# A change to a kernel

A Trainium2 kernel in Tile for eight cores. Each change is traced through the code before it is run; then its result is given, and at the end why.

## The inputs

From the reference program:

~~~python
kernel_name = 'mk_seq_postln_d1_jaxref_r4_3b8f8a'
~~~

The reference program's inputs, by name, type and shape, before any split over the cores:

~~~text
L0_attn_hidden_states: bfloat16 [8, 512, 512]
L0_attn_in_proj_w: bfloat16 [2048, 512]
L0_attn_conv_w: bfloat16 [1024, 4]
L0_attn_conv_b: bfloat16 [1024]
L0_attn_x_proj_w: bfloat16 [64, 1024]
L0_attn_dt_proj_w: bfloat16 [1024, 32]
L0_attn_dt_proj_b: bfloat16 [1024]
L0_attn_A_log: bfloat16 [1024, 16]
L0_attn_D: bfloat16 [1024]
L0_attn_out_proj_w: bfloat16 [512, 1024]
L0_ffn_gate_w: bfloat16 [8, 512]
L0_ffn_expert_w: bfloat16 [8, 512, 512]
L0_ffn_expert_b: bfloat16 [8, 512]
~~~

## The kernel

This version passes the check below.

~~~python
from concourse import mybir
import concourse.bass as bass
F32 = mybir.dt.float32
BF = mybir.dt.bfloat16
FH = mybir.dt.float16
AF = mybir.ActivationFunctionType
ALU = mybir.AluOpType
AX = ("core_a", "core_b", "hbm")
T = 128
NCH = 4
M = 8
NS = 16
NG = NCH * M * 4
VS = 1.0 / 64
NPE = 8
def input_shard_spec():
    return {
        "L0_attn_hidden_states": (AX, None, None),
        "L0_ffn_expert_w": (AX, None, None),
        "L0_attn_out_proj_w": (None, AX),
    }
def kernel(tc, ins, outs):
    nc = tc.nc
    PS = bass.MemoryType.PSUM
    g = {k.split("_", 2)[2] if k.startswith("L0_attn") or k.startswith("L0_ffn") else k: v for k, v in ins.items()}
    hid, w_in, conv_w, conv_b = g["hidden_states"], g["in_proj_w"], g["conv_w"], g["conv_b"]
    w_x, w_dt, b_dt, A_log, D_, w_o = g["x_proj_w"], g["dt_proj_w"], g["dt_proj_b"], g["A_log"], g["D"], g["out_proj_w"]
    gate_w, ew, eb = g["gate_w"], g["expert_w"], g["expert_b"]
    out = outs[0]
    groups = [list(range(8))]
    NPM = 4
    from contextlib import ExitStack
    with ExitStack() as st:
        pool = lambda name, bufs, **k: st.enter_context(tc.tile_pool(name=name, bufs=bufs, **k))
        cst = pool("cst", 1)
        stg = pool("stg", 2)
        wk = pool("wk", 2)
        wk1 = pool("wk1", 1)
        wk3 = pool("wk3", 3)
        dr = pool("dr", 2, space=bass.MemoryType.DRAM)
        pA = pool("pA", 1, space=PS)
        pB = pool("pB", 7 - 1 - NPM, space=PS)
        pY = pool("pY", 1, space=PS)
        pM = pool("pM", NPM, space=PS)
        st.enter_context(tc.manual_schedule(engines=None))
        x_sb = cst.tile([128, NCH, 512], BF, name="x_sb")
        ident = cst.tile([128, 128], BF, name="ident")
        identh = cst.tile([128, 128], FH, name="identh")
        ones = cst.tile([128, T], BF, name="ones")
        cw16 = cst.tile([128, M, 5], BF, name="cw16")
        cw = cst.tile([128, M, 5], F32, name="cw")
        smallw = wk3.tile([128, 2048], BF, name="h")
        xpn = smallw[:, 0:1024]
        dtn = smallw[:, 1024:2048].rearrange("p (m k) -> p m k", m=M)
        al = cst.tile([128, M, NS], BF, name="al")
        A32 = cst.tile([128, M, NS], F32, name="A32")
        D16 = cst.tile([128, M], BF, name="D16")
        gwn = wk3.tile([128, 512], BF, name="te")
        ebp = cst.tile([128, 512], BF, name="ebp")
        negm = cst.tile([128, 512], BF, name="negm")
        eps1 = cst.tile([128, 1], F32, name="eps1")
        bias1 = cst.tile([128, 1], F32, name="bias1")
        g16 = cst.tile([128, 128], BF, name="g16")
        wT = cst.tile([128, 4, 1024], BF, name="wT")
        wTz = cst.tile([128, 8, 512], BF, name="wTz")
        wall = cst.tile([128, 8, 5, 512], BF, name="wall")
        Dw = cst.tile([128, M, 5, 128], BF, name="Dw")
        DA = cst.tile([128, M, NPE, 128], BF, name="DA")
        DD = cst.tile([128, M, 128], BF, name="DD")
        xpT = cst.tile([128, M, 128], BF, name="xpT")
        dtT = cst.tile([128, 1024], BF, name="dtT")
        gwT = cst.tile([128, 4, 128], BF, name="gwT")
        xin = cst.tile([128, M, 3 + T], FH, name="xin")
        hl = cst.tile([128, M, NS], BF, name="hl")
        NDA = 8
        dAb = [cst.tile([128, 4, T], F32, name=f"dA{i}") for i in range(NDA)]
        wxs = stg.tile([128, 8, 512], BF, name="stg")
        wzs = stg.tile([128, 8, 512], BF, name="stg")
        nc.sync.dma_start(out=x_sb[:, 0, :], in_=hid[0, 0:128, :])
        def ld_wx(i):
            nc.sync.dma_start(out=wxs[:, 2 * i:2 * i + 2, :], in_=w_in[256 * i:256 * i + 256, :].rearrange("(m p) k -> p m k", p=128))
        pid = nc.scalar.partition_id()
        nc.scalar.dma_start(out=wzs[:, 0, :], in_=w_in[bass.ds(pid * 128 + 1024, 128), :])
        ld_wx(0)
        nc.sync.dma_start(out=cw16[:, :, 0:4], in_=conv_w[:, :].rearrange("(m p) k -> p m k", p=128))
        nc.sync.dma_start(out=cw16[:, :, 4:5], in_=conv_b[:].rearrange("(m p o) -> p m o", p=128, o=1))
        ld_wx(1)
        ld_wx(2)
        nc.sync.dma_start(out=al[:], in_=A_log[:, :].rearrange("(m p) n -> p m n", p=128))
        ld_wx(3)
        nc.gpsimd.memset(ident[:], 1.0)
        nc.gpsimd.affine_select(out=ident[:], in_=ident[:], pattern=[[-1, 128]], compare_op=ALU.is_equal, fill=0.0, base=0, channel_multiplier=1)
        nc.gpsimd.memset(eps1[:], 1e-5)
        nc.gpsimd.memset(bias1[:], 1.0)
        nc.gpsimd.affine_select(out=bias1[:], in_=bias1[:], pattern=[[0, 1]], compare_op=ALU.is_equal, fill=0.0, base=-32, channel_multiplier=1)
        nc.vector.memset(smallw[:], 0.0)
        nc.vector.memset(ones[:], 1.0)
        nc.vector.memset(negm[:], -1.0 / 512)
        nc.vector.memset(gwn[:], 0.0)
        nc.vector.memset(ebp[:], 0.0)
        nc.vector.memset(g16[:], 0.0)
        for i in range(NDA):
            nc.vector.memset(dAb[i][:, :, 0:1], 0.0)
        nc.sync.dma_start(out=xpn[0:32, :], in_=w_x[0:32, :])
        nc.sync.dma_start(out=xpn[64:80, :], in_=w_x[48:64, :])
        nc.sync.dma_start(out=xpn[96:112, :], in_=w_x[32:48, :])
        nc.sync.dma_start(out=dtn[:, :, 0:32], in_=w_dt[:, :].rearrange("(m p) k -> p m k", p=128))
        nc.sync.dma_start(out=dtn[:, :, 32:33], in_=b_dt[:].rearrange("(m p o) -> p m o", p=128, o=1))
        nc.sync.dma_start(out=D16[:], in_=D_[:].rearrange("(m p) -> p m", p=128))
        nc.sync.dma_start(out=x_sb[:, 1:4, :], in_=hid[0, 128:512, :].rearrange("(c p) k -> p c k", p=128))
        nc.sync.dma_start(out=gwn[0:8, :], in_=gate_w[:, :])
        alt = [0]
        only = {"p": None}
        def pmt(dt=F32, shape=(4, 128)):
            if only["p"]:
                p, nm = only["p"]
                return p.tile([128, *shape], dt, name=nm)
            if wide[0]:
                alt[0] = (alt[0] + 1) % 7
                p, nm = [(pM, "pm"), (pB, "pb"), (pM, "pm"), (pA, "pa"), (pM, "pm"), (pB, "pb"), (pM, "pm")][alt[0]]
                return p.tile([128, *shape], dt, name=nm)
            return pM.tile([128, *shape], dt, name="pm")
        wide = [True]
        def acopy(d, s):
            nc.scalar.copy(d, s)
        def vcopy(d, s):
            nc.vector.tensor_copy(d, s)
        def transpose4(dst, srcs, ev, dt=BF):
            p = pmt(dt)
            for j, s in enumerate(srcs):
                nc.tensor.transpose(p[:, j, :], s, (ident if dt == BF else identh)[:])
            ev(dst, p[:])
        def load_exp_ln(sid=6):
            nc.scalar.add_instruction(mybir.InstLoadActFuncSet(name=nc.get_next_instruction_name(), act_func_set_id=sid, engine=mybir.EngineType.Activation))
        def prep_w(m, ev):
            transpose4(wT[:, :, m * 128:(m + 1) * 128], [wxs[:, m, kt * 128:(kt + 1) * 128] for kt in range(4)], ev)
        def prep_wz():
            transpose4(wzs[:, 1, :].rearrange("p (a o) -> p a o", a=4), [wzs[:, 0, kt * 128:(kt + 1) * 128] for kt in range(4)], vcopy)
            with tc.collective(replica_groups=groups, shared_outs=[wTz[:]], sems=1) as cc:
                (recv,) = cc.sems
                inc = cc.remote_dma_broadcast_einops(wTz[:], wzs[:, 1, :], remote_sem=recv, repeat="R p f -> S p R f")
                cc.wait_inc(recv, inc, acquire=[wTz[:]])
        def prep_Dw(hf):
            for m, k in [(m, k) for m in range(hf * 4, hf * 4 + 4) for k in range(4)] + [(m, 4) for m in range(hf * 4, hf * 4 + 4)]:
                if True:
                    nc.vector.tensor_scalar(out=Dw[:, m, k, :], in0=ident[:], scalar1=cw[:, m, k:k + 1], scalar2=None, op0=ALU.mult)
        def prep_Dw_p(sl):
            n = sl.stop - sl.start
            nc.gpsimd.tensor_tensor(out=Dw[:, sl], in0=ident[:].unsqueeze(1).unsqueeze(1).to_broadcast([128, n, 5, 128]),
                                    in1=cw16[:, sl].unsqueeze(3).to_broadcast([128, n, 5, 128]), op=ALU.mult)
        def prep_xpT(hf, ev):
            transpose4(xpT[:, hf * 4:hf * 4 + 4, :], [xpn[:, (hf * 4 + j) * 128:(hf * 4 + j + 1) * 128] for j in range(4)], ev)
        def prep_dtT(hf, ev):
            transpose4(dtT[:, hf * 512:(hf + 1) * 512].rearrange("p (j d) -> p j d", j=4), [dtn[:, hf * 4 + j, :] for j in range(4)], ev)
        def prep_DA_v(m):
            for i in range(NPE):
                n = i + 4 * (i // 4)
                nc.vector.tensor_scalar(out=DA[:, m, i, :], in0=ident[:], scalar1=A32[:, m, n:n + 1], scalar2=None, op0=ALU.mult)
        def prep_DA_p(m):
            for i in range(2):
                nc.gpsimd.tensor_tensor(out=DA[:, m, 4 * i:4 * i + 4, :], in0=ident[:].unsqueeze(1).to_broadcast([128, 4, 128]),
                                        in1=A32[:, m, 8 * i:8 * i + 4].unsqueeze(2).to_broadcast([128, 4, 128]), op=ALU.mult)
        def prep_DD():
            nc.gpsimd.tensor_tensor(out=DD[:], in0=ident[:].unsqueeze(1).to_broadcast([128, M, 128]),
                                    in1=D16[:].unsqueeze(2).to_broadcast([128, M, 128]), op=ALU.mult)
        own = {}
        def own_load():
            own["n"] = stg.tile([128, 8, 512], BF, name="stg")
            nc.sync.dma_start(out=own["n"][:, 0:4, :], in_=ew[0].rearrange("(a p) k -> p a k", p=128))
            nc.sync.dma_start(out=own["n"][:, 4, :].rearrange("p (a k) -> p a k", a=4), in_=w_o[:, :].rearrange("(a p) k -> p a k", p=128))
            nc.sync.dma_start(out=ebp[0:8, :], in_=eb[:, :])
            own["t"] = stg.tile([128, 8, 512], BF, name="stg")
        def own_T(i):
            n, t = own["n"], own["t"]
            if i < 4:
                srcs = [n[:, a, i * 128:(i + 1) * 128] for a in range(4)]
            else:
                srcs = [n[:, 4, a * 128:(a + 1) * 128] for a in range(4)]
            if i < 4:
                transpose4(t[:, i, :].rearrange("p (a o) -> p a o", a=4), srcs, vcopy)
            else:
                p = pmt()
                for a in range(4):
                    nc.tensor.matmul(p[:].rearrange("p a o -> p (a o)"), srcs[a], negm[:], start=(a == 0), stop=False)
                for a in range(4):
                    nc.tensor.matmul(p[:, a, :], srcs[a], ident[:], start=False, stop=(a == 3))
                vcopy(t[:, i, :].bitcast(FH).rearrange("p (a o) -> p a o", a=4), p[:])
        def own_send():
            with tc.collective(replica_groups=groups, shared_outs=[wall[:]], sems=1) as cc:
                (recv,) = cc.sems
                inc = cc.remote_dma_broadcast_einops(wall[:], own["t"][:, 0:5, :], remote_sem=recv, repeat="R p a f -> S p R a f")
                cc.wait_inc(recv, inc, acquire=[wall[:]])
        def prep_gate():
            transpose4(gwT[:], [gwn[:, kt * 128:(kt + 1) * 128] for kt in range(4)], vcopy)
        S = [dict() for _ in range(NCH)]
        def pro_xT(c, ev=acopy):
            s = S[c]
            s["xT"] = wk.tile([128, 4, T], BF, name="xT")
            transpose4(s["xT"][:], [x_sb[:, c, kt * 128:(kt + 1) * 128] for kt in range(4)], ev)
            s["xin"] = xin
            if c == 0:
                nc.gpsimd.memset(xin[:, :, 0:3], 0.0)
            else:
                nc.gpsimd.tensor_copy(xin[:, :, 0:3], xin[:, :, T:T + 3])
        def mm_w(c, p, j, m):
            for kt in range(4):
                w = wT[:, kt, m * 128:(m + 1) * 128] if m < 8 else wTz[:, m - 8, kt * 128:(kt + 1) * 128]
                nc.tensor.matmul(p[:, j, :], w, S[c]["xT"][:, kt, :], start=(kt == 0), stop=(kt == 3))
        def pro_in(c, i, ev=acopy):
            s = S[c]
            hf, j = i // 4, i % 4
            if j == 0:
                s["pin"] = pmt()
            mm_w(c, s["pin"], j, i)
            if j == 3:
                ev(s["xin"][:, hf * 4:hf * 4 + 4, 3:3 + T], s["pin"][:])
        def pro_conv(c, m):
            s = S[c]
            hf, j = m // 4, m % 4
            if j == 0:
                s["pc", hf] = pmt()
            p = s["pc", hf]
            for k in range(4):
                nc.tensor.matmul(p[:, j, :], Dw[:, m, k, :], s["xin"][:, m, k:k + T], start=(k == 0), stop=False)
            nc.tensor.matmul(p[:, j, :], Dw[:, m, 4, :], ones[:], start=False, stop=True)
        def pro_z(c, i):
            s = S[c]
            hf, j = i // 4, i % 4
            if j == 0:
                s["pz", hf] = pmt()
            mm_w(c, s["pz", hf], j, 8 + i)
            if i == 0:
                s["sz"] = wk.tile([128, M, T], FH, name="sz")
            if j == 3:
                acopy(s["sz"][:, hf * 4:hf * 4 + 4, :], s["pz", hf][:])
        def silu_x(c, hf):
            s = S[c]
            if hf == 0:
                s["xc"] = wk.tile([128, M, T], FH, name="xc")
            nc.scalar.activation(s["xc"][:, hf * 4:hf * 4 + 4, :], s["pc", hf][:], AF.Silu)
        def silu_z(c):
            sz = S[c]["sz"]
            nc.scalar.activation(sz[:], sz[:], AF.Silu)
        def pro_silu(c):
            silu_x(c, 0)
            silu_x(c, 1)
            silu_z(c)
            if c == 1:
                silu_z(0)
                S[0]["zdone"] = G
            load_exp_ln()
        def pro_xp(c):
            s = S[c]
            xc = s["xc"]
            p = pmt(F32, (512,))
            s["pxp"] = p
            for m in range(M):
                nc.tensor.matmul(p[:, 0:T], xpT[:, m, :], xc[:, m, :], start=(m == 0), stop=(m == M - 1))
        def pro_xp2(c):
            s = S[c]
            xc, p = s["xc"], s["pxp"]
            for m in range(M):
                nc.tensor.matmul(p[:, T:T + NS], xc[:, m, :], xpT[:, m, 96:112], start=(m == 0), stop=(m == M - 1))
            s["dtC"] = wk.tile([128, T], BF, name="dtC")
            s["BT"] = wk.tile([128, NS], F32, name="BT")
            if c == 0:
                nc.vector.tensor_scalar(out=s["dtC"][:], in0=p[:, 0:T], scalar1=bias1[:], scalar2=None, op0=ALU.add)
                nc.vector.tensor_copy(s["BT"][:], p[:, T:T + NS])
            else:
                nc.scalar.activation(s["dtC"][:], p[:, 0:T], AF.Identity, bias=bias1[:])
                nc.scalar.copy(s["BT"][:], p[:, T:T + NS])
            cd = dr.tile([NS, T], BF, name="cd")
            nc.sync.dma_start(out=cd[:], in_=s["dtC"][64:80, :])
            s["Cb"] = wk.tile([128, NS, T], BF, name="Cb")
            nc.sync.dma_start(out=s["Cb"][:], in_=cd[:].partition_broadcast(128))
        def pro_Bd(c, q):
            s = S[c]
            if q == 0:
                s["Bd"] = wk.tile([128, NS, T], BF, name="Bd")
            s["nBd"] = q + 1
            if c == 0:
                for n in range(4 * q, 4 * q + 4):
                    nc.vector.tensor_scalar(out=s["Bd"][:, n, :], in0=ident[:], scalar1=s["BT"][:, n:n + 1], scalar2=None, op0=ALU.mult)
            else:
                nc.gpsimd.tensor_tensor(out=s["Bd"][:, 4 * q:4 * q + 4, :], in0=ident[:].unsqueeze(1).to_broadcast([128, 4, 128]),
                                        in1=s["BT"][:, 4 * q:4 * q + 4].unsqueeze(2).to_broadcast([128, 4, 128]), op=ALU.mult)
        def pro_dt(c, hf):
            s = S[c]
            if hf == 0:
                s["dl"] = wk.tile([128, M, T], BF, name="dl")
            p = pmt()
            for j in range(4):
                m = hf * 4 + j
                nc.tensor.matmul(p[:, j, :], dtT[:, m * 128:(m + 1) * 128], s["dtC"][:], start=True, stop=True)
            a = wk.tile([128, 4, T], F32, name="spa")
            nc.scalar.activation(a[:], p[:], AF.Abs)
            nc.scalar.activation(a[:], a[:], AF.Exp, scale=-1.0)
            nc.scalar.activation(a[:], a[:], AF.Ln, bias=1.0)
            s["spp", hf] = (p, a)
        def pro_sp(c, hf):
            s = S[c]
            p, a = s["spp", hf]
            sl = slice(hf * 4, hf * 4 + 4)
            nc.vector.scalar_tensor_tensor(out=s["dl"][:, sl, :], in0=p[:], scalar=0.0, in1=a[:], op0=ALU.max, op1=ALU.add)
            u = wk.tile([128, 4, T], BF, name="u")
            nc.vector.tensor_tensor(out=u[:], in0=s["dl"][:, sl, :], in1=s["xc"][:, sl, :], op=ALU.mult)
            s["u", hf] = u
            if hf == 1:
                s["uready"] = True
        def pro_u(c, hf):
            s = S[c]
            if hf == 0:
                s["uT"] = wk.tile([128, 1024], BF, name="uT")
            transpose4(s["uT"][:, hf * 512:(hf + 1) * 512].rearrange("p (j d) -> p j d", j=4), [s["u", hf][:, j, :] for j in range(4)], acopy)
        def pro_da0(c):
            s = S[c]
            e = wk1.tile([128, M, NS], F32, name="e0")
            nc.gpsimd.tensor_tensor(out=e[:], in0=A32[:], in1=s["dl"][:, :, 0:1].to_broadcast([128, M, NS]), op=ALU.mult)
            s["e0"] = e
        def pro_da0b(c):
            s = S[c]
            e = s["e0"]
            s["da0"] = wk1.tile([128, M, NS], F32, name="da0")
            nc.scalar.activation(s["da0"][:], e[:], AF.Exp)
        gt = {}
        def on_pe(G):
            return G % 4 == 0 or (G % 4 == 2 and G < 3 * 32)
        def g_pa(G):
            c, m, q = G // 32, (G // 4) % 8, G % 4
            s = S[c]
            pa = pA.tile([128, 4, T], F32, name="pa")
            for j in range(4):
                nc.tensor.matmul(pa[:, j, :], DA[:, m, 2 * q + j, :], s["dl"][:, m, :], start=True, stop=True)
            s["pa", m, q] = pa
        def g_exp(G):
            c, m, q = G // 32, (G // 4) % 8, G % 4
            dA = dAb[G % NDA]
            if on_pe(G):
                nc.scalar.activation(dA[:, :, 1:], S[c]["pa", m, q][:, :, 1:], AF.Exp)
            else:
                for j in range(4):
                    n = 4 * q + j
                    nc.scalar.activation(dA[:, j, 1:], S[c]["dl"][:, m, 1:], AF.Exp, scale=A32[:, m, n:n + 1])
        def g_pb(G):
            c, m, q = G // 32, (G // 4) % 8, G % 4
            s = S[c]
            pb = pB.tile([128, 4, T], F32, name="pb")
            nc.tensor.matmul(pb[:].rearrange("p a t -> p (a t)"), s["uT"][:, m * 128:(m + 1) * 128],
                             s["Bd"][:, 4 * q:4 * q + 4, :].rearrange("p a t -> p (a t)"), start=True, stop=(c == 0))
            if c > 0:
                nc.tensor.matmul(pb[:, :, 0], ident[:], gt[c, m][:, 4 * q:4 * q + 4], start=False, stop=True)
            s["pb", m, q] = pb
        def g_gt(c, m):
            if 0 < c < NCH:
                gt[c, m] = wk3.tile([128, NS], BF, name="gt")
                nc.gpsimd.tensor_tensor(out=gt[c, m][:], in0=S[c]["da0"][:, m, :], in1=hl[:, m, :], op=ALU.mult)
        def g_scan(G):
            c, m, q = G // 32, (G // 4) % 8, G % 4
            s = S[c]
            if q == 0:
                s["h", m] = wk3.tile([128, NS, T], BF, name="h")
            nc.vector.tensor_tensor_scan(s["h", m][:, 4 * q:4 * q + 4, :].rearrange("p a t -> p (a t)"),
                                         dAb[G % NDA][:].rearrange("p a t -> p (a t)"), s["pb", m, q][:].rearrange("p a t -> p (a t)"),
                                         0.0, ALU.mult, ALU.add)
        def g_prod(G):
            c, m, q = G // 32, (G // 4) % 8, G % 4
            s = S[c]
            h = s["h", m]
            if G >= NG - 2:
                if G == NG - 2:
                    s["pr", m, 3] = wk3.tile([128, 8, T], BF, name="pr")
                eng, sl = (nc.gpsimd, slice(0, 4)) if G == NG - 2 else (nc.vector, slice(4, 8))
                eng.tensor_tensor(out=s["pr", m, 3][:, sl, :], in0=h[:, 4 * q:4 * q + 4, :], in1=s["Cb"][:, 4 * q:4 * q + 4, :], op=ALU.mult)
                return
            pr = wk3.tile([128, 8, T], BF, name="pr")
            k = 4 * (q - 1)
            nc.gpsimd.tensor_tensor(out=pr[:], in0=h[:, k:k + 8, :], in1=s["Cb"][:, k:k + 8, :], op=ALU.mult)
            s["pr", m, q] = pr
            if c == NCH - 1 and q == 3:
                nc.gpsimd.tensor_tensor(out=pr[:, 0:4, :], in0=pr[:, 0:4, :], in1=pr[:, 4:8, :], op=ALU.add)
            if q == 3 and c + 1 < NCH:
                nc.gpsimd.tensor_copy(hl[:, m, :], h[:, :, T - 1])
        def g_py(G, half):
            c, m, q = G // 32, (G // 4) % 8, G % 4
            s = S[c]
            if q == 1 and half == 0:
                s["py", m] = py4[:, m % 4, :] if G < NG - 4 else pB.tile([128, 4, T], F32, name="pb")[:, 0, :]
            py = s["py", m]
            if q == 1 and half == 0:
                nc.tensor.matmul(py, DD[:, m, :], s["xc"][:, m, :], start=True, stop=False)
            n = 2 if c == NCH - 1 and q == 3 and G < NG - 1 else 4
            for j in range(n * half, n * half + n):
                nc.tensor.matmul(py, ident[:], s["pr", m, q][:, j, :], start=False, stop=(q == 3 and j == 2 * n - 1))
        def g_gate(c, m):
            s = S[c]
            s[f"g{m}"] = True
            if m == 0:
                s["yg"] = wk.tile([128, M, T], BF, name="yg")
            nc.vector.tensor_tensor(out=s["yg"][:, m, :], in0=s["py", m], in1=s["sz"][:, m, :], op=ALU.mult)
        def ln_stats(src, tail=False):
            st6 = wk1.tile([128, 6], F32, name="st6")
            mv = wk.tile([128, 2], F32, name="mv")
            rs = wk.tile([128, 2], F32, name="rs")
            nc.vector.bn_stats(st6[:], src)
            nc.vector.bn_aggr(mv[:], st6[:])
            if not tail:
                nc.vector.tensor_scalar(out=rs[:, 1:2], in0=mv[:, 0:1], scalar1=-1.0, scalar2=None, op0=ALU.mult)
            return rs, mv
        def ln_scale(rsmv):
            rs, mv = rsmv
            nc.scalar.activation(rs[:, 0:1], mv[:, 1:2], AF.Ln, bias=eps1[:])
            nc.scalar.activation(rs[:, 0:1], rs[:, 0:1], AF.Exp, scale=-0.5)
        def ln_apply(dst, src, rsmv, tail=False):
            rs, mv = rsmv
            if tail != 2:
                ln_scale(rsmv)
            if tail == 1:
                nc.vector.tensor_scalar(out=dst, in0=src, scalar1=mv[:, 0:1], scalar2=rs[:, 0:1], op0=ALU.subtract, op1=ALU.mult)
                return
            nc.scalar.activation(rs[:, 1:2], rs[:, 1:2], AF.Copy, scale=rs[:, 0:1])
            nc.scalar.activation(dst, src, AF.Identity, bias=rs[:, 1:2], scale=rs[:, 0:1])
        def epi_out(c, i):
            s = S[c]
            if i == 0:
                s["po"] = pmt(F32, (512,))
                nc.tensor.matmul(s["po"][:], ident[:], x_sb[:, c, :], start=True, stop=False)
            for m in ((0, 1), (2, 3, 4), (5, 6, 7), (5,), (6,), (7,))[i]:
                nc.tensor.matmul(s["po"][:], s["yg"][:, m, :], wall[:, m, 4, :].bitcast(FH), start=False, stop=(m == M - 1))
        def epi_vT(c, ms):
            s = S[c]
            if not ms:
                s["vT"] = pA.tile([128, 4, T], F32, name="pa")
                nc.tensor.matmul(s["vT"][:], negm[:, 0:128], s["xs"][:, 0:1, :].to_broadcast([128, 4, T]), start=True, stop=False)
            for kt in range(4):
                if not ms:
                    nc.tensor.matmul(s["vT"][:, kt, :], ident[:], s["xT"][:, kt, :], start=False, stop=False)
                for m in ms:
                    nc.tensor.matmul(s["vT"][:, kt, :], wall[:, m, 4, kt * 128:(kt + 1) * 128].bitcast(FH), s["yg"][:, m, :], start=False, stop=(m == M - 1 and kt == 3))
        def epi_xs(c):
            s = S[c]
            xs = s["xs"] = wk1.tile([128, 2, T], FH, name="xs")
            nc.gpsimd.tensor_tensor(out=xs[:], in0=s["xT"][:, 0:2, :], in1=s["xT"][:, 2:4, :], op=ALU.add)
            nc.gpsimd.tensor_tensor(out=xs[:, 0, :], in0=xs[:, 0, :], in1=xs[:, 1, :], op=ALU.add)
        def epi_vTc(c):
            s = S[c]
            s["x1T"] = wk.tile([128, 4, T], FH, name="x1T")
            nc.scalar.activation(s["x1T"][:], s["vT"][:], AF.Copy, scale=VS)
        def epi_rsv(c):
            s = S[c]
            s["rsv"] = wk1.tile([128, 1], F32, name="rsv")
            nc.vector.tensor_scalar(out=s["rsv"][:], in0=s["rs1"][0][:, 0:1], scalar1=1.0 / VS, scalar2=None, op0=ALU.mult)
        def epi_ln1(c):
            s = S[c]
            s["rs1"] = ln_stats(s["po"][:])
            if c == NCH - 1:
                ln_scale(s["rs1"])
        def epi_ln1b(c):
            s = S[c]
            s["x1"] = wk.tile([128, 512], FH, name="x1")
            ln_apply(s["x1"][:], s["po"][:], s["rs1"], 2 if c == NCH - 1 else 0)
        def epi_x1T(c):
            s = S[c]
            s["x1T"] = wk.tile([128, 4, T], FH, name="x1T")
            transpose4(s["x1T"][:], [s["x1"][:, kt * 128:(kt + 1) * 128] for kt in range(4)], acopy, FH)
        def epi_gate1(c):
            s = S[c]
            p = pmt(F32, (512,))
            for kt in range(4):
                nc.tensor.matmul(p[:, 0:8], s["x1T"][:, kt, :], gwT[:, kt, 0:8], start=(kt == 0), stop=(kt == 3))
            s["plg"] = p
        def epi_gate1b(c):
            s = S[c]
            p = s["plg"]
            lg = wk1.tile([128, 8], F32, name="lg")
            nc.vector.tensor_copy(lg[:], p[:, 0:8])
            t8 = wk1.tile([128, 8], F32, name="t8")
            nc.vector.max(t8[:], lg[:])
            nm = wk1.tile([128, 1], F32, name="nm")
            if c == NCH - 1:
                epi_rsv(c)
            rv = S[c].get("rsv")
            if rv is None:
                nc.vector.tensor_scalar(out=nm[:], in0=t8[:, 0:1], scalar1=-1.0, scalar2=None, op0=ALU.mult)
            else:
                nc.vector.tensor_scalar(out=nm[:], in0=t8[:, 0:1], scalar1=rv[:], scalar2=-1.0, op0=ALU.mult, op1=ALU.mult)
            e8 = wk1.tile([128, 8], F32, name="e8")
            s["gate"] = (lg, t8, e8, nm)
        def epi_gate1c(c):
            lg, t8, e8, nm = S[c]["gate"]
            rv = S[c].get("rsv")
            nc.scalar.activation(e8[:], lg[:], AF.Exp, bias=nm[:], scale=1.0 if rv is None else rv[:])
        def epi_gate2(c):
            s = S[c]
            lg, t8, e8, nm = s["gate"]
            ge = wk.tile([128, 8], F32, name="ge")
            sm = wk1.tile([128, 1], F32, name="sm")
            nc.vector.scalar_tensor_tensor(out=ge[:], in0=lg[:], scalar=t8[:, 1:2], in1=e8[:], op0=ALU.is_ge, op1=ALU.mult, accum_out=sm[:])
            nc.vector.reciprocal(sm[:], sm[:])
            nc.vector.tensor_scalar(out=ge[:], in0=ge[:], scalar1=sm[:], scalar2=None, op0=ALU.mult)
            s["ge"] = s["gs"] = ge
            if "rsv" in s:
                s["gs"] = wk1.tile([128, 8], F32, name="gs")
                nc.vector.tensor_scalar(out=s["gs"][:], in0=ge[:], scalar1=s["rsv"][:], scalar2=None, op0=ALU.mult)
            nc.vector.tensor_copy(g16[:, 0:8], ge[:])
        def epi_gate3(c):
            s = S[c]
            pt = pmt(BF)
            nc.tensor.transpose(pt[:, 0, :], g16[:], ident[:])
            s["gT"] = wk1.tile([128, 128], BF, name="gT")
            nc.scalar.copy(s["gT"][:], pt[:, 0, :])
        def epi_moe_mm(c, e, half=None):
            s = S[c]
            if half != 1:
                s["pe", e] = pmt(F32, (512,))
            for kt in (range(4) if half is None else range(2 * half, 2 * half + 2)):
                nc.tensor.matmul(s["pe", e][:], s["x1T"][:, kt, :], wall[:, e, kt, :], start=(kt == 0), stop=(kt == 3))
        def epi_moe_ev(c, e):
            s = S[c]
            if e in DVE_E[c]:
                if e == DVE_E[c][0]:
                    s["acc"] = wk1.tile([128, 512], FH, name="acc")
                nc.vector.scalar_tensor_tensor(out=s["acc"][:], in0=s["pe", e][:], scalar=s["gs"][:, e:e + 1],
                                               in1=(s["x1"] if e == DVE_E[c][0] else s["acc"])[:], op0=ALU.mult, op1=ALU.add)
            else:
                te = wk3.tile([128, 512], BF, name="te")
                nc.scalar.activation(te[:], s["pe", e][:], AF.Copy, scale=s["gs"][:, e:e + 1])
                s["te", e] = te
        def acc_h(c, w, x, h=(0, 1), **k):
            for i in h:
                nc.tensor.matmul(S[c]["pfh"][i], w, x[:, 256 * i:256 * i + 256], start=k.get("start", False), stop=k.get("stop", False))
        def epi_moe_pf(c, alone=False):
            s = S[c]
            if c == NCH - 1:
                s["pfh"] = [pmt(F32, (512,))[:, 0:256], pY.tile([128, 4, T], F32, name="py4")[:].rearrange("p a t -> p (a t)")[:, 0:256]]
                acc_h(c, s["gT"][:], ebp, start=True)
                return
            s["pf"] = pmt(F32, (512,))
            nc.tensor.matmul(s["pf"][:], s["gT"][:], ebp[:], start=True, stop=alone)
        def epi_moe_acc(c, e):
            s = S[c]
            if e == 7:
                nc.tensor.matmul(s["pf"][:], identh[:], s["acc"][:], start=False, stop=True)
            elif e not in DVE_E[c] and c == NCH - 1:
                acc_h(c, ident[:], s["te", e])
            elif e not in DVE_E[c]:
                nc.tensor.matmul(s["pf"][:], ident[:], s["te", e][:], start=False, stop=False)
        def epi_fin(c):
            s = S[c]
            s["rs2"] = ln_stats(s["pf"][:], c == NCH - 1)
        def epi_finb(c):
            s = S[c]
            rs = s["rs2"]
            s["res"] = wk1.tile([128, 512], BF, name="res")
            ln_apply(s["res"][:], s["pf"][:], rs, c == NCH - 1)
        def epi_send(c):
            s = S[c]
            ev = stg.tile([128, 8, 512], BF, name="stg")
            with tc.collective(replica_groups=groups, shared_outs=[ev[:]], sems=1) as cc:
                (recv,) = cc.sems
                inc = cc.remote_dma_broadcast_einops(ev[:], s["res"][:], remote_sem=recv, repeat="R p f -> S p R f")
                cc.wait_inc(recv, inc, acquire=[ev[:]])
            s["ev"] = ev
        def epi_store(c):
            nc.sync.dma_start(out=out[:, c * 128:(c + 1) * 128, :].rearrange("r p f -> p r f"), in_=S[c]["ev"][:])
        def fin_last(c):
            s = S[c]
            st = wk1.tile([128, 2, 6], F32, name="st2")
            mv = wk.tile([128, 2], F32, name="mv")
            rs = wk.tile([128, 2], F32, name="rs")
            for i in range(2):
                nc.vector.bn_stats(st[:, i, :], s["pfh"][i])
            nc.vector.bn_aggr(mv[:], st[:])
            ln_scale((rs, mv))
            ev = [wk.tile([128, NS, T], BF, name="Bd") for i in range(2)]
            ev = [e[:].rearrange("p (r a) t -> p r (a t)", r=8) for e in ev]
            res = [wk1.tile([128, 256], BF, name=f"res{i}") for i in range(2)]
            for i in range(2):
                nc.vector.tensor_scalar(out=res[i][:], in0=s["pfh"][i], scalar1=mv[:, 0:1], scalar2=rs[:, 0:1], op0=ALU.subtract, op1=ALU.mult)
            with tc.collective(replica_groups=groups, shared_outs=ev, sems=2) as cc:
                inc = [cc.remote_dma_broadcast_einops(ev[i], res[i][:], remote_sem=cc.sems[i], repeat="R p f -> S p R f") for i in range(2)]
                for i in range(2):
                    cc.wait_inc(cc.sems[i], inc[i], acquire=[ev[i]])
            for i in range(2):
                (nc.sync if i == 0 else nc.scalar).dma_start(out=out[:, c * 128:(c + 1) * 128, 256 * i:256 * i + 256].rearrange("r p f -> p r f"), in_=ev[i])
        def U(cost, gap, f, *a, act=0.0, ps=0, need=0, tag=None, after=()):
            def run():
                f(*a)
            run.nm = getattr(f, '__name__', '') + str(a)
            run.head = run.early = False
            run.ch = ch = a[0] if a else 0
            run.act, run.ps, run.need, run.tag, run.after = act, ps, max(need, ps), tag and (ch, tag), [((ch, t), lag) for t, lag in after]
            return (cost, gap, run)
        def four(i, act=0.43):
            return dict(ps={0: 1, 3: -1}.get(i % 4, 0), act=act if i % 4 == 3 else 0.0)
        def pro_phase1(c):
            L = [U(264, 0, pro_xT, c, act=0.43, need=1)]
            L += [U(264, 2 if i == 0 else 0, pro_in, c, i, **four(i)) for i in range(8)]
            L += [U(330, 0, pro_conv, c, i, ps=int(i % 4 == 0)) for i in range(4)]
            L += [U(264, 0, pro_z, c, i, **four(i)) for i in range(8)]
            L += [U(330, 0, pro_conv, c, i, ps=int(i % 4 == 0)) for i in range(4, 8)]
            return L
        def pro_phase2(c):
            A = [U(528, 1, pro_xp, c, ps=1), U(528, 0, pro_xp2, c, act=0.3, ps=-1), U(264, 2, pro_dt, c, 0, act=1.4, ps=1), U(264, 0, pro_dt, c, 1, act=1.4, ps=1),
                 U(0, 3, pro_sp, c, 0, ps=-1), U(0, 0, pro_sp, c, 1, ps=-1), U(0, 0, pro_da0, c), U(0, 3, pro_da0b, c, act=0.2)]
            B = [U(264, 1, pro_u, c, 0, act=0.43, need=1), U(264, 0, pro_u, c, 1, act=0.43, need=1)]
            return A, B
        def weave(A, B):
            out_ = []
            na, nb = len(A), len(B)
            ib = 0
            for ia, a in enumerate(A):
                out_.append(a)
                while ib * na < (ia + 1) * nb and ib < nb:
                    out_.append(B[ib])
                    ib += 1
            return out_ + B[ib:]
        def epi_units(c):
            def ev(e):
                return U(0, 0, epi_moe_ev, c, e, act=0.0 if e in DVE_E[c] else 0.52, ps=-1, tag=f"ev{e}", after=((f"mm{e}", 1), ("g2", 1)))
            def mm(e):
                return [U(530, 0, epi_moe_mm, c, e, 0, ps=1, after=(("xt", 0),)), U(530, 0, epi_moe_mm, c, e, 1, tag=f"mm{e}")]
            L = [U(800, 0, epi_out, c, 0, ps=1), U(800, 0, epi_out, c, 1), U(800, 0, epi_out, c, 2, tag="o"),
                 U(0, 0, epi_ln1, c, tag="ls", after=(("o", 1),)), U(0, 0, epi_ln1b, c, act=0.95, ps=-1, tag="ln", after=(("ls", 1),)),
                 U(264, 0, epi_x1T, c, act=0.43, need=1, tag="xt", after=(("ln", 0),)),
                 U(100, 0, epi_gate1, c, ps=1, tag="g1", after=(("xt", 0),)), U(0, 0, epi_gate1b, c, ps=-1, tag="g1b", after=(("g1", 1),)),
                 U(0, 0, epi_gate1c, c, act=0.2, tag="g1c", after=(("g1b", 1),)), U(0, 0, epi_gate2, c, tag="g2", after=(("g1c", 0.5),)),
                 *mm(0), *mm(1),
                 U(60, 0, epi_gate3, c, act=0.15, need=1, tag="g3", after=(("g2", 1),)), U(264, 0, epi_moe_pf, c, ps=1, after=(("g3", 0.2),))]
            for e in range(8):
                L.append(ev(e))
                if e + 2 < 8:
                    L += mm(e + 2)
                if e > 0 and (e - 1) not in DVE_E[c]:
                    L.append(U(264, 0, epi_moe_acc, c, e - 1, after=((f"ev{e-1}", 0),)))
            L += [U(264, 0, epi_moe_acc, c, 7, tag="acc", after=(("ev7", 1),)), U(0, 0, epi_fin, c, tag="fs", after=(("acc", 1),)), U(0, 0, epi_finb, c, act=0.95, ps=-1, tag="fin", after=(("fs", 1),)),
                  U(0, 0, epi_send, c, tag="send", after=(("fin", 1),)), U(0, 0, epi_store, c, after=(("send", 4),))]
            for i in range(10):
                L[i][2].head = i < 7
                L[i][2].early = True
            if c == NCH - 2:
                L[7:14] = [L[10], L[7], L[11], L[8], L[12], L[13], L[9]]
                L.insert(18, L.pop(15))
            return L
        def pro_list(c):
            L = []
            P1 = pro_phase1(c + 1) if c + 1 < NCH else []
            if c == 0:
                L += [U(264, 0, pro_dt, 0, 1, act=1.4, ps=1), ] + [U(0, 1, pro_sp, 0, 1, ps=-1), U(264, 1, pro_u, 0, 1, act=0.43, need=1)]
                L += [U(0, 0, own_load)]
                L += [U(264, 1 if i == 0 else 0, pro_z, 0, i, **four(i)) for i in range(8)]
            if c + 1 == NCH:
                return L
            A, B = pro_phase2(c + 1)
            if c > 0:
                P1 = P1[:13] + [U(0, "s8", lambda: None)] + P1[13:]
            L += P1 + [U(0, "hole5" if c == 0 else "hole4", pro_silu, c + 1, ps=-2)]
            if c == 0:
                L += [U(264, 0, own_T, i, need=1) for i in range(5)] + [U(264, 0, prep_gate, need=1), U(0, 0, own_send)]
            L += A + B
            return L
        DVE_E = {0: (1, 4, 7), 1: (1, 7), 2: (1, 4, 7), 3: (1, 3, 4, 5, 6)}
        ASC = 0.78
        DBG = True
        load_exp_ln()
        warm = pY.tile([128, 4, T], F32, name="py4")
        def warm_up(n):
            for i in range(n):
                nc.tensor.matmul(warm[:, i % 4, :], ident[:], ident[:], start=True, stop=True)
        def Dw_v(m, ks):
            for k in ks:
                nc.vector.tensor_scalar(out=Dw[:, m, k, :], in0=ident[:], scalar1=cw[:, m, k:k + 1], scalar2=None, op0=ALU.mult)
        warm_up(14)
        pro_xT(0, vcopy)
        warm_up(4)
        nc.vector.tensor_copy(cw[:, 0:4, :], cw16[:, 0:4, :])
        prep_w(0, acopy)
        prep_w(1, vcopy)
        Dw_v(0, range(5))
        for sl in (slice(3, 4), slice(4, 6), slice(6, 8)):
            prep_Dw_p(sl)
        pro_in(0, 0)
        pro_in(0, 1)
        prep_w(2, acopy)
        prep_w(3, vcopy)
        Dw_v(1, range(3))
        prep_w(4, acopy)
        prep_w(5, vcopy)
        Dw_v(1, range(3, 5))
        Dw_v(2, range(2))
        pro_in(0, 2)
        pro_in(0, 3)
        nc.scalar.activation(A32[:], al[:], AF.Exp)
        load_exp_ln(18)
        prep_w(6, vcopy)
        prep_w(7, vcopy)
        Dw_v(2, range(2, 5))
        pro_in(0, 4)
        pro_in(0, 5)
        for m in range(2):
            pro_conv(0, m)
        pro_in(0, 6)
        pro_in(0, 7, vcopy)
        nc.vector.tensor_scalar(out=A32[:], in0=A32[:], scalar1=-1.0, scalar2=None, op0=ALU.mult)
        for m in range(2, 3):
            prep_DA_p(m)
        prep_DD()
        prep_wz()
        prep_DA_p(3)
        for m in range(2, 4):
            pro_conv(0, m)
        silu_x(0, 0)
        prep_xpT(0, vcopy)
        prep_xpT(1, vcopy)
        for i in range(4, 8):
            pro_conv(0, i)
        silu_x(0, 1)
        load_exp_ln()
        prep_dtT(0, vcopy)
        prep_dtT(1, vcopy)
        pro_xp(0)
        pro_xp2(0)
        pro_dt(0, 0)
        pro_Bd(0, 0)
        prep_DA_v(0)
        pro_sp(0, 0)
        g_pa(0)
        pro_u(0, 0)
        pro_Bd(0, 1)
        prep_DA_v(1)
        for m in range(4, 8):
            prep_DA_p(m)
        nc.gpsimd.tensor_copy(identh[:], ident[:])
        wide[0] = False
        py4 = pY.tile([128, 4, T], F32, name="py4")
        LE = NDA - 2
        CMAX = 1000.0
        BUD = [1000.0, 750.0, 750.0, 800.0]
        npa = 0
        exp_done = {-1: 0.0, -2: 0.0}
        act_free = 0.0
        for n in range(2):
            g_exp(n)
            exp_done[n] = 0.0
            npa += 1
        g_pb(0)
        PYL = 4
        GDL = 3
        pq, eqs, gates = [], [], []
        psum = [0]
        rel = []
        res = {}
        stt = {"p": [9, 0.0], "e": [9, 0.0]}
        done = {"p": 0.0, "e": 0.0}
        def ready(q, key, k, force):
            cost, gap, f = q[0]
            if psum[0] + f.need + sum(t > G for t in rel) > NPM:
                return False
            if gap == "s8":
                return k >= GDL + 4
            if f.nm.startswith("epi_out") and f.nm.endswith("2)") and G < 32 * (f.ch + 1) + 5 + GDL:
                return False
            if f.nm.startswith("pro_z") and f.nm.endswith("3)") and G < 32 * (f.ch - 1) + 5 + GDL:
                return False
            if isinstance(gap, str):
                return force or npa - G >= 5
            if force:
                return True
            if any(G < res.get(t, 1e9) + lag for t, lag in f.after):
                return False
            if stt[key][0] < min(gap, 3) or (gap and G < stt[key][1] - 0.3):
                return False
            return f.act < 0.9 or npa - G >= 4
        def emit(q, key, k):
            nonlocal act_free
            cost, gap, f = q.pop(0)
            f()
            hole = int(gap[4:]) if isinstance(gap, str) and gap[0] == "h" else 0
            if DBG:
                print('DBG', key, G // 32, k, npa - G, round(act_free - G, 2), f.nm, psum[0], round(credit, 0))
            act_free = max(act_free, G) + ASC * (hole + f.act)
            psum[0] += f.ps
            rel[:] = [t for t in rel if t > G]
            if f.act or hole:
                for _ in range(max(-f.ps, 1 if f.need > f.ps == 0 else 0)):
                    rel.append(act_free)
            done[key] += cost
            if f.nm.startswith("pro_xp2"):
                bdq.extend((min(act_free + 0.5 + 2 * i, G - k + 22 + 2 * i), G // 32 + 1, i) for i in range(4))
            if f.tag:
                res[f.tag] = act_free if f.act else G
            stt[key][0] = 0
            if hole or f.act:
                stt[key][1] = act_free
            elif gap:
                stt[key][1] = 0.0
            return cost
        credit = 0.0
        last_pe = 0
        bdq = [(99, 0, 2), (99, 0, 3)]
        sq = []
        held = []
        for G in range(NG):
            k = G % 32
            c = G // 32
            if k == 0 and G < NG:
                assert not pq, len(pq)
                pq = pro_list(c)
                stt["p"] = [9, 0.0]
                done["p"] = 0.0
            if k == 6 and 0 < c < NCH:
                eqs.append(epi_units(c - 1))
            P = G - PYL - 2 - GDL
            if P >= 0 and P % 4 == 3:
                gates.append((P // 32, (P // 4) % 8))
            while gates and (gates[0][0] > 0 or G >= S[0].get("zdone", 99) + 3):
                g_gate(*gates.pop(0))
            if bdq and G % 2 == 0 and G >= bdq[0][0]:
                _, bc, bi = bdq.pop(0)
                pro_Bd(bc, bi)
            if G + 1 < NG:
                while bdq and (G + 1) // 32 == bdq[0][1] and bdq[0][2] <= (G + 1) % 4:
                    _, bc, bi = bdq.pop(0)
                    pro_Bd(bc, bi)
                g_pb(G + 1)
            emitted = 0
            while npa < NG and npa <= G + LE and emitted < 2 and (npa < 32 or "uready" in S[npa // 32]):
                if on_pe(npa):
                    if exp_done.get(last_pe, 0.0) > G - 0.3 and npa > G + 2:
                        break
                    g_pa(npa)
                    last_pe = npa
                g_exp(npa)
                act_free = max(act_free, G) + ASC * (0.45 if on_pe(npa) else 1.1)
                exp_done[npa] = act_free
                npa += 1
                emitted += 1
            if G == NG - 1:
                g_gate(c, 5)
            if G < NG:
                g_scan(G)
                if G % 4 == 3 and G + 5 < NG and G >= 27:
                    g_gt((G + 5) // 32, ((G + 5) // 4) % 8)
                if G % 2 == 1 or G == NG - 2:
                    g_prod(G)
            for half in range(2):
                P = G - PYL - half
                if P >= 0 and P % 2 == 1 and P < NG:
                    g_py(P, half)
            for key in stt:
                stt[key][0] += 1
            if NG - 9 <= G < NG - 5 and not held and psum[0] + sum(t > G for t in rel) < NPM:
                held.append(1)
                psum[0] += 1
            if G == NG - 20:
                epi_xs(c)
            if G == NG - 8:
                epi_vT(c, ())
            if G == NG - 6:
                epi_vT(c, (0, 1, 2, 3))
            if G == NG - 5:
                assert held
                epi_out(c, 0)
            if G == NG - 4:
                epi_vT(c, (4,))
            if G == NG - 3:
                epi_out(c, 1)
            credit = min(credit + BUD[c] + (100.0 if k < 16 and 0 < c < 3 else 0.0), CMAX)
            force = k >= 26
            for q in eqs:
                while q and q[0][2].nm.startswith(("epi_send", "epi_store")):
                    sq.append(q.pop(0))
            eqs = [q for q in eqs if q]
            if sq and ready(sq, "e", k, False):
                emit(sq, "e", k)
            while pq or eqs:
                order = [q for q in eqs if q and q[0][2].head] + [pq] + [q for q in eqs if q and not q[0][2].head]
                pick = None
                for q in order:
                    key = "p" if q is pq else "e"
                    if not q:
                        continue
                    if key == "e":
                        if q is not eqs[0] and (not q[0][2].early or (q[0][2].need and psum[0] + q[0][2].need + sum(t > G for t in rel) >= NPM)):
                            continue
                        if q[0][2].need and not ready(q, key, k, False):
                            for i in range(1, min(4, len(q))):
                                if q[i][2].nm.startswith("epi_moe_ev") and ready(q[i:], key, k, False):
                                    q.insert(0, q.pop(i))
                                    break
                    fo = force and key == "p"
                    if ready(q, key, k, fo) and (fo or q[0][0] == 0 or credit >= q[0][0] / 2):
                        pick = q
                        break
                if pick is None:
                    break
                credit -= emit(pick, "p" if pick is pq else "e", k)
                if pick is not pq and not pick:
                    eqs = [q for q in eqs if q]
            if k == 31:
                print("DBG", c, [len(q) for q in eqs], credit)
        c = NCH - 1
        s = S[c]
        rest = sq + [u for q in eqs for u in q]
        while any(u[2].nm.startswith(("epi_moe_pf", "epi_gate", "epi_x1T", "epi_ln1")) for u in rest):
            rest.pop(0)[2]()
        def run(kind, n=99, e=None):
            i = 0
            while i < len(rest) and n > 0:
                if rest[i][2].nm.startswith(kind):
                    rest.pop(i)[2]()
                    n -= 1
                else:
                    i += 1
        def run_acc():
            left = {u[2].nm[-2] for u in rest if u[2].nm.startswith("epi_moe_ev")}
            while rest and any(u[2].nm.startswith("epi_moe_acc") for u in rest) and next(u[2].nm[-2] for u in rest if u[2].nm.startswith("epi_moe_acc")) not in left:
                run("epi_moe_acc", 1)
        g_py(NG - 5, 1)
        g_gate(c, 6)
        g_py(NG - 3, 0)
        g_py(NG - 3, 1)
        g_py(NG - 1, 0)
        g_py(NG - 1, 1)
        g_gate(c, 7)
        epi_vT(c, (5,))
        epi_out(c, 3)
        epi_vT(c, (6,))
        epi_out(c, 4)
        epi_vT(c, (7,))
        epi_vTc(c)
        epi_out(c, 5)
        todo = {u[2].nm.split(",")[1].strip() for u in rest if u[2].nm.startswith("epi_moe_mm")}
        ready_ev = [u for u in rest if u[2].nm.startswith("epi_moe_ev") and u[2].nm[-2] not in todo]
        run("epi_moe_ev", len(ready_ev))
        while any(u[2].nm.startswith("epi_moe_mm") for u in rest):
            run("epi_moe_mm", 2)
            if any(u[2].nm.startswith("epi_moe_mm") for u in rest):
                run("epi_moe_ev", 1)
        run_acc()
        epi_ln1(c)
        only["p"] = pA, "pa"
        epi_gate1(c)
        only["p"] = pB, "pb"
        run("epi_moe_ev")
        run_acc()
        epi_moe_mm(c, 0)
        epi_gate1b(c)
        run("epi_fin", 1)
        epi_gate1c(c)
        run("epi_finb")
        run("epi_send")
        epi_ln1b(c)
        epi_moe_mm(c, 1)
        epi_gate2(c)
        only["p"] = pM, "pm"
        epi_moe_mm(c, 2)
        x7 = wk3.tile([128, 512], BF, name="te")
        nc.vector.tensor_scalar(out=x7[:], in0=s["x1"][:], scalar1=s["ge"][:, 7:8], scalar2=None, op0=ALU.mult)
        epi_moe_ev(c, 0)
        only["p"] = pA, "pa"
        epi_gate3(c)
        only["p"] = pM, "pm"
        epi_moe_ev(c, 1)
        epi_moe_mm(c, 3)
        epi_moe_ev(c, 2)
        epi_moe_mm(c, 4)
        epi_moe_pf(c)
        x7T = wk3.tile([128, 8, T], BF, name="pr")
        only["p"] = pA, "pa"
        transpose4(x7T[:, 0:4, :], [x7[:, kt * 128:(kt + 1) * 128] for kt in range(4)], acopy)
        only["p"] = pB, "pb"
        epi_moe_acc(c, 0)
        epi_moe_ev(c, 3)
        epi_moe_mm(c, 5)
        epi_moe_ev(c, 4)
        epi_moe_acc(c, 2)
        epi_moe_mm(c, 6)
        epi_moe_ev(c, 5)
        epi_moe_ev(c, 6)
        for h in range(2):
            for kt in range(4):
                acc_h(c, x7T[:, kt, :], wall[:, 7, kt, :], (h,))
        for h in range(2):
            acc_h(c, identh[:], s["acc"], (h,), stop=True)
        only["p"] = None
        run("epi_store")
        fin_last(c)
        assert not rest, [u[2].nm for u in rest]
~~~

## The check

Each version is built for the chip and then run in the instruction-level simulator with its race detector on. The run must end, and the outputs must be finite and agree with the reference within bounds. A version can fail by a data race, a semaphore race, a deadlock, NaN or inf, wrong values, a read of memory that it has not written, or a refusal by the build. The simulator fills memory that was never written with NaN and refuses most reads of bytes that still belong to an earlier tile. Tile gives a tile its slot at its first write; tiles of one tag take their slots in the order in which the code first writes them, while other ready work may be reordered; a deadlock over slots is found when the kernel is built.

## Change 1, to the kernel above

~~~diff
--- before.py
+++ after.py
@@ -380,6 +380,12 @@
                 nc.gpsimd.tensor_tensor(out=pr[:, 0:4, :], in0=pr[:, 0:4, :], in1=pr[:, 4:8, :], op=ALU.add)
             if q == 3 and c + 1 < NCH:
                 nc.gpsimd.tensor_copy(hl[:, m, :], h[:, :, T - 1])
+        py_log, gate_log = [], []
+        def apart(inst, i, mine, others):
+            for j, o in others[-24:]:
+                if (i - j) % 4:
+                    tc.declare_no_dep(inst.ins, o, reason="separate columns")
+            mine.append((i, inst.ins))
         def g_py(G, half):
             c, m, q = G // 32, (G // 4) % 8, G % 4
             s = S[c]
@@ -387,16 +393,17 @@
                 s["py", m] = py4[:, m % 4, :] if G < NG - 4 else pB.tile([128, 4, T], F32, name="pb")[:, 0, :]
             py = s["py", m]
             if q == 1 and half == 0:
-                nc.tensor.matmul(py, DD[:, m, :], s["xc"][:, m, :], start=True, stop=False)
+                apart(nc.tensor.matmul(py, DD[:, m, :], s["xc"][:, m, :], start=True, stop=False), 8 * c + m, py_log, gate_log)
             n = 2 if c == NCH - 1 and q == 3 and G < NG - 1 else 4
             for j in range(n * half, n * half + n):
-                nc.tensor.matmul(py, ident[:], s["pr", m, q][:, j, :], start=False, stop=(q == 3 and j == 2 * n - 1))
+                apart(nc.tensor.matmul(py, ident[:], s["pr", m, q][:, j, :], start=False, stop=(q == 3 and j == 2 * n - 1)), 8 * c + m, py_log, gate_log)
         def g_gate(c, m):
             s = S[c]
             s[f"g{m}"] = True
             if m == 0:
                 s["yg"] = wk.tile([128, M, T], BF, name="yg")
-            nc.vector.tensor_tensor(out=s["yg"][:, m, :], in0=s["py", m], in1=s["sz"][:, m, :], op=ALU.mult)
+            i = nc.vector.tensor_tensor(out=s["yg"][:, m, :], in0=s["py", m], in1=s["sz"][:, m, :], op=ALU.mult)
+            apart(i, 8 * c + m, gate_log, py_log)
         def ln_stats(src, tail=False):
             st6 = wk1.tile([128, 6], F32, name="st6")
             mv = wk.tile([128, 2], F32, name="mv")
~~~

### Trace

1. The hunks in order.
- Hunk 1 adds `py_log`, `gate_log` and `apart`. `apart` calls `tc.declare_no_dep(inst.ins, o, ...)` for up to 24 entries of the other log whose index differs modulo 4. It touches no memory.
- Hunk 2a wraps the `DD` matmul of `g_py`, which writes `py`, with index `8 * c + m`.
- Hunk 2b wraps the four (or two) `ident` matmuls that accumulate `pr` into `py`.
- Hunk 2c wraps the VectorE multiply of `g_gate`, which reads `s["py", m]` in PSUM and `sz`, and writes `yg`.
No shape, tag, pool or operand changes.

2. What bank do these touch? `py4 = pY.tile([128, 4, T], F32, name="py4")` has 4 x 128 x 4 = 2048 bytes per partition, which is exactly one PSUM bank. `py4[:, m % 4, :]` is a 512-byte column block of that bank over all 128 partitions. So m = 0, 1, 2, 3 are four blocks of one bank, in all four quadrants. Only the last m of chunk 3 uses a `pB` tile (`G < NG - 4` is false there).

3. Which pairs keep their edge? Indices i and j with `(i - j) % 4` zero keep it: gate m against its own py matmuls, and the py of m + 4 against gate m. The true data edges by column are therefore not named. Each m issues 1 + 8 = 9 matmuls, so 24 entries cover the latest two blocks and part of a third. Older pairs keep their edges, which only costs waits. Column values are not put in question by the declarations as printed.

4. Do the accumulation bits suffer? The `DD` matmul has `start=True`, which clears bits over the whole bank. Block m has its last matmul at G = 4m + 8 (P = 4m + 3, half 1), and block m + 1 starts at G = 4m + 9. TensorE matmuls complete in program order, so no group is open when the next clears. A gate reads data, not bits. This is closed by the order of the `g_py` calls.

5. Can a TensorE write to one block run beside a VectorE read of another? Run the loop for m = 0, c = 1 as a middle case, local numbering. `P = G - PYL - 2 - GDL` is G - 9, so gate 0 is queued at G = 12, at the top of the iteration. At G = 11, `g_py` half 0 has P = 7: four matmuls of block 1. At G = 12, half 1 has P = 7: four more matmuls of block 1, in the code after gate 0. Before the change each of these eight was ordered with gate 0 by the tracking of the bank. Now their indices differ by 1 and the edge is declared away in both directions.

6. Is there another path that orders gate 0 with the half-1 matmuls at G = 12? The order there is gate 0 on VectorE; `g_pb(13)` on TensorE; `g_scan(12)` on VectorE; then the block-1 matmuls on TensorE. `pB` has 7 - 1 - 4 = 2 slots, so `g_pb(13)` waits for the slot of pb(11), released by scan 11. Gate 0 comes after scan 11 in the VectorE queue. So both gate 0 and pb(13) may start when scan 11 ends, and the block-1 matmuls follow pb(13). Their other operand, `s["pr", 1, 3]`, comes from GpSimd after scan 7, earlier than gate 0. Any `g_pa` between them waits on ScalarE through `pA`. None of these waits covers gate 0.

7. Could block 2 also be reached? At G = 13, `g_pb(14)` waits for scan 12, which is behind gate 0 on VectorE, and the block-2 `DD` matmul follows pb(14). That pair remains ordered through the slot wait. So the exposure is the half-1 matmuls of block 1, not everything.

8. And the half-0 matmuls at G = 11, which precede gate 0 in the code? They follow pb(12), which waits for scan 10. Gate 0 waits for its own block's matmuls, finished at G = 8, and sits behind scan 11. Scan 11 needs pb(11), issued at G = 10. No wait of VectorE covers the TensorE work at G = 11 after pb(11), so this pair is unordered too, although scan 11 often gives it time to finish.

9. First and last trips. The first gates of chunk 0 are held until `S[0]["zdone"] + 3`, then drained one after another, while `g_py` continues in the same bank; same-column edges still hold m + 4 back, and neighbouring columns are free. On the last trip m = 7 of chunk 3 lies in a `pB` bank, and the preceding gates 5 and 6 read `py4`. The pattern of step 6 repeats for most m in between.

10. Do separate columns make it safe? The Trainium skill's PSUM page states that two engines on one bank and 32-partition quadrant at once collide whether they touch the same bytes or disjoint columns, TensorE write against VectorE read included, and that colliding reads return wrong data. It says to guard by bank and quadrant, not by address. Both accesses here cover all 128 partitions, so no quadrant separates them. The comment "separate columns" does not close the question.

11. Remaining places. `gate_log` and `py_log` exist before `g_py` is first called. `.ins` on the returned instructions and the exact handling of `declare_no_dep` are not printed; nothing rests on them beyond the stated meaning. The engine operands are unchanged, with one PSUM input to the VectorE multiply. No slot wait is added, so no new cycle appears.

12. Weighing. The only fault found is the removed ordering between `py4` writes by TensorE and gate reads by VectorE in one bank. It recurs for almost every m, and no slot wait replaces it for the neighbouring block. Wrong values would be only a consequence of it. The forecast is that the race check reports a PSUM bank conflict. The doubt left is whether the check counts disjoint columns of a bank.

Verdict before the run: it fails with a data race (chance of passing: 25 in 100).

### Result

The version failed with a data race.

~~~text
concourse.bass_interp.WorkerRaceCondition: Worker process crashed during simulation: 1 (exit code 1), 2 (exit code 1), 3 (exit code 1), 4 (exit code 1), 5 (exit code 1), 6 (exit code 1), 7 (exit code 1), 8 (exit code 1)
Worker 1 raised bass_rust.PsumBankConflict: PSUM bank conflict (core 0): DVE READ(py4_504) and the earlier PE WRITE(py4_504) both use PSUM bank 3, partitions 0-31, and nothing orders them: the earlier instruction is PE instruction #948 and engine DVE is only synchronized with PE instructions through #938. Two engines may not access one 2048-byte PSUM bank within the same 32-partition quadrant at the same time, reads included and whether or not their bytes overlap (here partitions 0-127 on PE and 0-127 on DVE): the bank is one single-ported RAM per partition and the hardware does not arbitrate. [cut]
Prior Instruction I-1009 :  PE Matmult out=[dt.float32@py4_504_set+384:[[512, 128], [1, 128]]] in=[dt.bfloat16@pr_840_set+896:[[1024, 128], [1, 128]], dt.bfloat16@ident_126_set:[[128, 128], [1, 128]]] start_tensor_calc=False stop_tensor_calc=False tile_size=(128, 128) tile_position=(0, 0) ldweights=False  update:S[PE_88]+=4 layer=timed_kernel
Current Instruction I-1001 : DVE TensorTensor wait:S[Activation_88]>=81 out=[dt.bfloat16@yg_1000_set:[[1024, 128], [1, 128]]] in=[dt.float32@py4_504_set:[[512, 128], [1, 128]], dt.float16@sz_620_set:[[1024, 128], [1, 128]]] op=AluOpType.mult  layer=timed_kernel
Prior Instruction Traceback:
File "kernel.py", line 855, in kernel
g_py(P, half)
File "kernel.py", line 399, in g_py
apart(nc.tensor.matmul(py, ident[:], s["pr", m, q][:, 
~~~

## Why change 1 failed

Another version passed the same check. Against the failing version (the hunks that bear on the fault; 3 others are left out):

~~~diff
--- before.py
+++ after.py
@@ -380,12 +380,6 @@
                 nc.gpsimd.tensor_tensor(out=pr[:, 0:4, :], in0=pr[:, 0:4, :], in1=pr[:, 4:8, :], op=ALU.add)
             if q == 3 and c + 1 < NCH:
                 nc.gpsimd.tensor_copy(hl[:, m, :], h[:, :, T - 1])
-        py_log, gate_log = [], []
-        def apart(inst, i, mine, others):
-            for j, o in others[-24:]:
-                if (i - j) % 4:
-                    tc.declare_no_dep(inst.ins, o, reason="separate columns")
-            mine.append((i, inst.ins))
         def g_py(G, half):
             c, m, q = G // 32, (G // 4) % 8, G % 4
             s = S[c]
@@ -393,17 +387,16 @@
                 s["py", m] = py4[:, m % 4, :] if G < NG - 4 else pB.tile([128, 4, T], F32, name="pb")[:, 0, :]
             py = s["py", m]
             if q == 1 and half == 0:
-                apart(nc.tensor.matmul(py, DD[:, m, :], s["xc"][:, m, :], start=True, stop=False), 8 * c + m, py_log, gate_log)
+                nc.tensor.matmul(py, DD[:, m, :], s["xc"][:, m, :], start=True, stop=False)
             n = 2 if c == NCH - 1 and q == 3 and G < NG - 1 else 4
             for j in range(n * half, n * half + n):
-                apart(nc.tensor.matmul(py, ident[:], s["pr", m, q][:, j, :], start=False, stop=(q == 3 and j == 2 * n - 1)), 8 * c + m, py_log, gate_log)
+                nc.tensor.matmul(py, ident[:], s["pr", m, q][:, j, :], start=False, stop=(q == 3 and j == 2 * n - 1))
         def g_gate(c, m):
             s = S[c]
             s[f"g{m}"] = True
             if m == 0:
                 s["yg"] = wk.tile([128, M, T], BF, name="yg")
-            i = nc.vector.tensor_tensor(out=s["yg"][:, m, :], in0=s["py", m], in1=s["sz"][:, m, :], op=ALU.mult)
-            apart(i, 8 * c + m, gate_log, py_log)
+            nc.vector.tensor_tensor(out=s["yg"][:, m, :], in0=s["py", m], in1=s["sz"][:, m, :], op=ALU.mult)
         def ln_stats(src, tail=False):
             st6 = wk1.tile([128, 6], F32, name="st6")
             mv = wk.tile([128, 2], F32, name="mv")
~~~

`py4` is one 2048-byte bank, and `py4[:, m % 4, :]` gives each m a 512-byte column block of it over all 128 partitions. `apart` calls `tc.declare_no_dep` against each of the last 24 entries of the other log with `(i - j) % 4` nonzero, so within that window edges between TensorE writes and gate reads in different blocks disappear.

The named gate reads offset 0 into the start of `yg_1000`, hence m = 0. The named matmul writes at element 384, byte 1536, hence block 3, from `pr` offset 896, row 7. This is likely chunk 0, m = 3, q = 1, half 1 at G = 18, because chunk 0's gates are held until `zdone` + 3. When that matmul is traced, 3 - 0 is nonzero modulo 4 and the edge is dropped. VectorE is synchronized with TensorE only through #938, and the matmul is #948.

The rule is in the message and the Trainium skill's PSUM page: two engines may not share a bank and quadrant at once, even on disjoint columns.

Hunks 1 and 2 delete `apart` and its calls. That restores Tile's tracking of the bank, which protected the passing kernel: a cure, not a silenced check. A chip would be harmed too: the page records collision errors and wrong reads for this pairing when the accesses overlap in time.

The trace in hindsight. The forecast was right. Steps 5 and 10 decided it, and step 9 covers chunk 0's held gates, where the reported pair lies.

Step 3 is false: "Each m issues 1 + 8 = 9 matmuls". `g_py` runs for q = 1 and q = 3 with two halves each, so it is 1 + 8 + 8 = 17 (13 for chunk 3's m below 7). Outside chunk 3, 24 entries therefore hold one block's worth of matmuls and 7 more, not "the latest two blocks and part of a third".

The result settles step 12's doubt: disjoint columns count. The neighbouring-block pairs of steps 6 and 8 were not run to a report; the named pair is blocks 0 and 3.

To carry over. When a change declares two instructions independent because their PSUM columns differ, check whether they run on different engines and share a 2 KiB bank and 32-partition quadrant; disjoint columns do not separate them.
